# A change to a kernel

A Trainium2 kernel in raw Bass. Each change is traced through the code before it is run; then its result is given, and at the end why.

## The inputs

From the reference program:

~~~python
kernel_name = 'mk_vit_tower_cls_d1_tok_img1024_r4_9d7a92'
~~~

The reference program's inputs, by name, type and shape:

~~~text
x: float32 [64, 96, 96, 3]
cls_tok: float32 [1, 1, 256]
L0_tok_W_proj: float32 [256, 768]
L0_tok_b_proj: float32 [256]
L0_tok_pos_emb: float32 [36, 256]
L0_attn_W_qkv: float32 [256, 768]
L0_attn_b_qkv: float32 [768]
L0_attn_W_out: float32 [256, 256]
L0_attn_b_out: float32 [256]
L0_ffn_w1: float32 [1024, 256]
L0_ffn_conv_w: float32 [1024, 1, 3]
L0_ffn_conv_b: float32 [1024]
L0_ffn_w2: float32 [256, 1024]
~~~

## The kernel

This version passes the check below. Parts that the changes do not touch are left out, as marked.

~~~python
from contextlib import ExitStack
import numpy as np
import concourse.bass as bass
from concourse import mybir
F32 = mybir.dt.float32
BF16 = mybir.dt.bfloat16
ALU = mybir.AluOpType
ACT = mybir.ActivationFunctionType
AX = mybir.AxisListType
IMAGES, SIDE, CHANNELS = 64, 96, 3
PATCH = 16
GRID = SIDE // PATCH
TOKENS = GRID * GRID + 1
E = 256
HEADS = 16
DH = E // HEADS
HIDDEN = 1024
PATCH_DIM = PATCH * PATCH * CHANNELS
STRIP = PATCH * CHANNELS
# ... lines 20 to 25 stand in the diff
GROUPS = IMAGES // GI
GT = GI * TOKENS
HALF = GT // 2
HI = GI // 2
TILES = -(-GT // P)
ROWS = [min(P, GT - t * P) for t in range(TILES)]
BAND = GI * GRID
PC = PATCH_DIM // P
EC = E // P
HC = HIDDEN // P
PAIRS = GI // 2
SPAN = 64 + TOKENS
HH = HEADS // 2
TRI = 3
TK = TRI * TOKENS
NTRI = -(-HEADS // TRI)
DV = DH + 1
PITCH = TOKENS + 1
BANK = 512
# ... lines 45 to 78 stand in the diff
    ctx = ExitStack()
    with ctx:
        def sb(name, shape, dt=F32):
            return ctx.enter_context(nc.sbuf_tensor(name, shape, dt))
        def sem(name):
            return ctx.enter_context(nc.semaphore(name))
        cst = sb("cst", [P, C_ALL])
        ident, ones = cst[:, C_ID:C_ID + P], cst[:, C_ONE:C_ONE + P]
        identb = sb("identb", [P, P], BF16)
        wpT = sb("wpT", [P, PC, E])
        wqkv = sb("wqkv", [P, EC, 3 * E])
        wout = sb("wout", [P, EC, E])
        t1 = sb("t1", [P, EC, HIDDEN], BF16)
        t2 = sb("t2", [P, HC, E], BF16)
        bqk = sb("bqk", [P, 4])
        bv = sb("bv", [P, E])
        bo = sb("bo", [P, E])
        cw = sb("cw", [P, HC, 3])
        cb = sb("cb", [P, HC])
        table = sb("table", [P, TILES, E])
        wstat = sb("wstat", [P, 12])
        xr = sb("xr", [BAND, GRID, PATCH_DIM])
        patT = sb("patT", [P, PC, GT])
        h0 = sb("h0", [P, TILES, E])
# ... lines 103 to 116 stand in the diff
        PTW = NTRI * SPAN
        pT = region[:, 3 * GT:3 * GT + 2 * PTW].rearrange("p (s j q) -> p s j q", s=2, j=NTRI)
        o_tok = region[:, 3 * GT + 2 * PTW:3 * GT + 2 * PTW + 2 * E].rearrange("p (s e) -> p s e", s=2)
        assert 3 * GT + 2 * PTW + 2 * E <= HC * GT
        mxb = sb("mxb", [P, 2, HEADS])
        recb = sb("recb", [P, 2, HEADS])
        oT = xlnT
        h1 = sb("h1", [P, TILES, E])
        st2 = sb("st2", [P, TILES, 6])
# ... lines 126 to 131 stand in the diff
        rbc = sb("rbc", [P, GT])
        hs = sb("hs", [P, 2, GI * PITCH + 2])
        acc = sb("acc", [P, 3, GT])
        amax = sb("amax", [P, GT])
# ... lines 136 to 147 stand in the diff
        held = sem("held")
        vscr = nc.dram_tensor("vscr", [GT, E], F32).ap()
        tscr = nc.dram_tensor("tscr", [GT, E], F32).ap()
        S = {name: sem(name) for name in PER_GROUP}
        def upto(name, g, n=None):
            k = PER_GROUP[name]
            return g * k + (k if n is None else n) + CREDIT.get(name, 0)
        ld_cst, ld_wp, ld_w, ld_small, ld_tab, ld_w12 = (sem(n) for n in (
            "ld_cst", "ld_wp", "ld_w", "ld_small", "ld_tab", "ld_w12"))
        tab_sum, tab_stored, tab_loaded, tab_zero = (sem(n) for n in ("tab_sum", "tab_stored", "tab_loaded", "tab_zero"))
# ... lines 158 to 164 stand in the diff
        for s in range(PAIRS + 3):
            MID += [(k, s - d) for k, d in (("scores", 0), ("turn_probs", 1), ("values", 2), ("turn_out", 3))
# ... lines 167 to 180 stand in the diff
                if 0 <= c - 1 < HC:
                    order.append(("conv", c - 1))
                if 0 <= c - 2 < HC:
# ... lines 184 to 196 stand in the diff
                    if name in steps:
                        steps[name](g + 1 if name in FRONT_STEPS else g, i)
            play(FRONT0, -1)
            if "setup_end" in steps:
                steps["setup_end"]()
# ... lines 202 to 210 stand in the diff
            def load_x(g):
                for wp in range(GRID):
                    sp.dma_start(xr[:, wp, :].rearrange("p (i k) -> p i k", i=PATCH), x_v[g, wp])\
                        .then_inc(S["x_loaded"], 16)
            sp.dma_start(wp_raw, w_proj.rearrange("(m p) k -> p m k", p=P)).then_inc(ld_wp, 16)
            load_x(0)
            sp.dma_start(wqkv[:, :, :], w_qkv.rearrange("(m p) n -> p m n", p=P)).then_inc(ld_w, 16)
            sp.dma_start(wout[:, :, :], w_out.rearrange("(m p) n -> p m n", p=P)).then_inc(ld_w, 16)
            sp.dma_start(w1_raw.rearrange("p (c k) -> p c k", c=HC), w1.rearrange("(c p) k -> p c k", p=P))\
# ... lines 220 to 246 stand in the diff
        @block.gpsimd
# ... lines 248 to 265 stand in the diff
            def norm1(g, t):
# ... lines 267 to 307 stand in the diff
            act.dma_start(pt37[0:1, 0, :], cls_tok.rearrange("a b e -> (a b) e")).then_inc(ld_tab, 16)
            act.dma_start(pt37[1:TOKENS, 0, :], pos).then_inc(ld_tab, 16)
            act.dma_start(pt37[1:TOKENS, 1, :],
                          b_proj.rearrange("(a e) -> a e", a=1).to_broadcast([TOKENS - 1, E])).then_inc(ld_tab, 16)
            act.dma_start(bqk[:, :], b_qkv[0:2 * E].rearrange("(m p) -> p m", p=P),
                          allow_slow_non_contiguous=True).then_inc(ld_small, 16)
            act.dma_start(bv[:, :], b_qkv[2 * E:3 * E].rearrange("(a e) -> a e", a=1).to_broadcast([P, E]))\
                .then_inc(ld_small, 16)
            act.dma_start(bo[:, :], b_out.rearrange("(a e) -> a e", a=1).to_broadcast([P, E])).then_inc(ld_small, 16)
            act.dma_start(cw[:, :, :], conv_w.rearrange("(c p) a k -> p c (a k)", p=P)).then_inc(ld_small, 16)
            act.dma_start(cb[:, :], conv_b.rearrange("(c p) -> p c", p=P), allow_slow_non_contiguous=True).then_inc(ld_small, 32)
            act.wait_ge(tab_sum, 1)
            act.dma_start(tscr.rearrange("(b n) e -> n b e", n=TOKENS),
                          pt37[:, 0:1, :].to_broadcast([TOKENS, GI, E])).then_inc(tab_stored, 16)
# ... lines 322 to 325 left out
            act.dma_start(table[0:ROWS[-1], TILES - 1, :], tscr[full:GT]).then_inc(tab_loaded, 16)
            for k in range(3):
                act.wait_ge(wpt_filled, k + 1)
# ... lines 329 to 346 stand in the diff
                               bank(4 + t % 2)[:, 0:2 * P].rearrange("p (m q) -> p m q", m=2)[:, :, 0:r], ACT.Copy)\
                    .then_inc(S["xnt_evac"], 1)
            def qk(g, i):
                n, m = QK[i]
                act.wait_ge(S["qk_filled"], upto("qk_filled", g, i + 1))
                dst = qT if m < 2 else kT
                act.activation(dst[:, m % 2, n * HALF:(n + 1) * HALF], bank(4 + i % 2)[:, 0:HALF], ACT.Identity,
                               bias=bqk[:, m:m + 1]).then_inc(S["qk_evac"], 1)
            def scores(g, p):
                act.wait_ge(S["sub"], upto("sub", g, p + 1))
                act.activation(probs[0:SPAN, p % 3], probs[0:SPAN, p % 3], ACT.Exp).then_inc(S["probs"], 1)
            def turn_probs(g, p):
                act.wait_ge(S["pt_filled"], upto("pt_filled", g, p + 1))
                if p >= 2:
                    act.wait_ge(S["av_filled"], upto("av_filled", g, p - 1))
                act.activation(pT[0:TK, p % 2].rearrange("p (a j) q -> p a j q", a=2),
                               bank(4, 2)[0:TK].rearrange("p (a c) -> p a c", a=2)[:, :, 0:3 * SPAN]
                               .rearrange("p a (j q) -> p a j q", j=3), ACT.Copy).then_inc(S["pt_evac"], 1)
# ... lines 365 to 382 left out
            def turn_quant(g, t):
                r = ROWS[t]
                act.wait_ge(S["q1t_filled"], upto("q1t_filled", g, t + 1))
                act.activation(q1T[:, :, t * P:t * P + r],
                               bank(6 + t % 2)[:, 0:P].bitcast(BF16).rearrange("p (m q) -> p m q", m=2)[:, :, 0:r],
                               ACT.Copy).then_inc(S["q1t_evac"], 1)
# ... lines 389 to 394 left out
            def row_scale1(g, t):
                row_scale(g, t, "rb_filled", small2[:, 5, :], "dg1")
            def rbc_copy(g, _):
                act.wait_ge(S["rb_filled"], upto("rb_filled", g))
                act.activation(rbc[:, :], bank(4, 2)[:, 0:GT], ACT.Copy).then_inc(S["rbc"], 1)
            def hidden(g, c):
# ... lines 401 to 403 left out
                act.activation(acc[:, c % 3].rearrange("p (b n) -> p b n", b=GI), taps(c, 1), ACT.Identity,
# ... lines 405 to 408 left out
                act.wait_ge(S["u"], upto("u", g, c + 1))
                act.activation(acc[:, c % 3], u[:, c], ACT.Abs).then_inc(S["mag"], 1)
            def row_scale2(g, t):
# ... lines 412 to 418 stand in the diff
        def _(pe):
            def transpose(dst, src):
                n = src.shape[0]
                idt = ident if src.dtype == F32 else identb
                return pe.transpose(dst, src, idt[0:n, 0:n])
            pe.wait_ge(ld_cst, 16)
            pe.wait_ge(ld_wp, 16)
            for k in range(3):
                for a in range(2):
                    for m in range(EC):
# ... lines 429 to 431 left out
                ins.then_inc(wpt_filled, 1)
            def pixels(g, f):
# ... lines 434 to 436 left out
                if f >= 2:
                    pe.wait_ge(S["xt_evac"], upto("xt_evac", g, f - 1))
                for k in range(3):
                    ins = transpose(bank(4 + f % 2)[:, k * BAND:(k + 1) * BAND],
                                    xr[:, 3 * w + k, c * P:(c + 1) * P])
                ins.then_inc(S["xt_filled"], 1)
            def patch(g, t):
                if t == 0:
                    pe.wait_ge(wpt_ready, 3)
                    pe.wait_ge(S["xt_evac"], upto("xt_evac", g))
                if t >= 2:
                    pe.wait_ge(S["h0_added"], upto("h0_added", g, t - 1))
                r = ROWS[t]
                for c in range(PC):
# ... lines 451 to 463 stand in the diff
                if i == 0:
                    pe.wait_ge(ld_w, 32)
                    pe.wait_ge(S["xnt_evac"], upto("xnt_evac", g))
                if i >= 2:
                    pe.wait_ge(S["qk_evac"], upto("qk_evac", g, i - 1))
                for k in range(EC):
                    ins = pe.matmul(bank(4 + i % 2)[:, 0:HALF], wqkv[:, k, m * P:(m + 1) * P],
                                    xlnT[:, k, n * HALF:(n + 1) * HALF], start=(k == 0), stop=(k == EC - 1))
                ins.then_inc(S["qk_filled"], 1)
            def vals(g, t):
                r = ROWS[t]
                if t == 0:
                    pe.wait_ge(S["h0_added"], upto("h0_added", g))
                if t >= 2:
                    pe.wait_ge(S["v_ready"], upto("v_ready", g, t - 1))
                for k in range(EC):
                    ins = pe.matmul(bank(6 + t % 2)[0:r, 0:E], xlnT[:, k, t * P:t * P + r], wqkv[:, k, 2 * E:3 * E],
                                    start=(k == 0), stop=(k == EC - 1))
                ins.then_inc(S["v_filled"], 1)
            def sbank(p):
                return 2 * ((p + 1) % 2)
# ... lines 485 to 492 stand in the diff
                    pe.wait_ge(S["sub"], upto("sub", g, p - 1))
                for m in range(EC):
                    for i in range(2):
                        img = 2 * p + i
                        w = 64 if i == 0 else TOKENS
                        ins = pe.matmul(bank(sbank(p) + m)[64 * i:64 * i + w, 0:HALF],
                                        qT[:, m, img * TOKENS:img * TOKENS + w],
                                        kb[:, m, img].rearrange("p h k -> p (h k)"), start=True, stop=True)
                ins.then_inc(S["s_filled"], 1)
            def turn_probs(g, p):
                pe.wait_ge(S["probs"], upto("probs", g, p + 1))
                if p >= 1:
                    pe.wait_ge(S["pt_evac"], upto("pt_evac", g, p))
                flat = probs[:, p % 3].rearrange("p h k -> p (h k)")
                for j in range(NTRI):
                    a = triple_start(j) * TOKENS
                    ins = transpose(bank(4 + j // 3)[0:TK, (j % 3) * SPAN:(j % 3 + 1) * SPAN], flat[0:SPAN, a:a + TK])
# ... lines 510 to 517 stand in the diff
                for j in range(NTRI):
                    h, n = TRI * j, min(TRI, HEADS - TRI * j)
                    for i in range(2):
# ... lines 521 to 527 stand in the diff
                pe.wait_ge(S["o_ready"], upto("o_ready", g, p + 1))
                if p >= 1:
                    pe.wait_ge(S["ot_evac"], upto("ot_evac", g, p))
                for m in range(EC):
                    ins = transpose(bank(7)[:, m * P:m * P + SPAN], o_tok[0:SPAN, p % 2, m * P:(m + 1) * P])
                ins.then_inc(S["ot_filled"], 1)
            def project(g, t):
                r = ROWS[t]
                if t == 0:
                    pe.wait_ge(S["ot_evac"], upto("ot_evac", g))
                    pe.wait_ge(S["sub"], upto("sub", g))
                if t >= 4:
                    pe.wait_ge(S["h1"], upto("h1", g, t - 3))
# ... lines 541 to 558 left out
            def row_scale1(g, t):
                row_scale(g, t, 4, "dg1", "rb_filled")
            def hidden(g, c):
                if c == 0:
                    pe.wait_ge(S["q1t_evac"], upto("q1t_evac", g))
                    pe.wait_ge(S["h1"], upto("h1", g))
                if c >= 2:
                    pe.wait_ge(S["hs"], upto("hs", g, c - 1))
                for n in range(2):
                    for k in range(EC):
                        ins = pe.matmul(bank(2 * (c % 2) + n)[:, 0:HALF], t1[:, k, c * P:(c + 1) * P],
                                        q1T[:, k, n * HALF:(n + 1) * HALF], start=(k == 0), stop=(k == EC - 1))
                ins.then_inc(S["g_filled"], 1)
            def turn_max(g, _):
                pe.wait_ge(S["amax"], upto("amax", g))
                for t in range(TILES):
                    ins = transpose(bank(0, 2)[0:ROWS[t], t * P:(t + 1) * P], amax[:, t * P:t * P + ROWS[t]])
# ... lines 576 to 590 stand in the diff
                pe.matmul(bank(0)[:, 0:2], ones, wstat[:, 0:2], start=True, stop=True).then_inc(w_tot, 1)
                pe.wait_ge(tern, 2)
                pe.wait_ge(identb_ready, 1)
                for m in range(EC):
                    for c in range(HC):
                        ins = transpose(bank(1 + m).bitcast(BF16)[:, c * P:(c + 1) * P],
                                        tern1[:, c * E + m * P:c * E + (m + 1) * P])
                    ins.then_inc(ternT_filled, 1)
                for half in range(2):
                    if half == 1:
                        pe.wait_ge(w_step, 3)
                    for c in range(HC // 2):
                        for m in range(EC):
                            ins = transpose(bank([3, 0][half]).bitcast(BF16)[:, (2 * c + m) * P:(2 * c + m + 1) * P],
# ... lines 605 to 625 stand in the diff
                    dve.wait_ge(tab_loaded, 32)
                dve.wait_ge(S["patch_filled"], upto("patch_filled", g, t + 1))
                dve.tensor_tensor(h0[0:r, t, :], bank(6 + t % 2)[0:r, 0:E], table[0:r, t, :], ALU.add)\
                    .then_inc(S["h0_added"], 1)
                dve.wait_ge(S["h0_added"], upto("h0_added", g, t + 1))
                dve.bn_stats(st1[0:r, t, :], h0[0:r, t, :]).then_inc(S["stats1"], 1)
                dve.wait_ge(S["stats1"], upto("stats1", g, t + 1))
                dve.sem_inc(held, 1)
                dve.bn_aggr(mv1[0:r, t, :], st1[0:r, t, :]).then_inc(S["mv1"], 1)
            def norm1(g, t):
# ... lines 636 to 651 stand in the diff
                    .rearrange("p m (h k) -> p m h k", h=HH)
            def scores(g, p):
                dve.wait_ge(S["s_filled"], upto("s_filled", g, p + 1))
                mx = mxb[0:SPAN, p % 2, :].rearrange("p (m h) -> p m h", m=2)
                dve.tensor_reduce(mx, sview(p), AX.X, ALU.max).then_inc(S["mx"], 1)
                dve.wait_ge(S["mx"], upto("mx", g, p + 1))
                if p >= 3:
                    dve.wait_ge(S["pt_filled"], upto("pt_filled", g, p - 2))
                dst = probs[0:SPAN, p % 3].rearrange("p (m h) k -> p m h k", m=2)
                dve.tensor_tensor(dst, sview(p), mx.unsqueeze(3).to_broadcast([SPAN, 2, HH, TOKENS]),
                                  ALU.subtract).then_inc(S["sub"], 1)
            def values(g, p):
                dve.wait_ge(S["av_filled"], upto("av_filled", g, p + 1))
                av = bank(6)[0:SPAN, 0:HEADS * DV].rearrange("p (h d) -> p h d", d=DV)
                dve.reciprocal(recb[0:SPAN, p % 2, :], av[:, :, DH]).then_inc(S["rec"], 1)
                dve.wait_ge(S["rec"], upto("rec", g, p + 1))
                if p >= 2:
                    dve.wait_ge(S["ot_filled"], upto("ot_filled", g, p - 1))
                dve.tensor_tensor(o_tok[0:SPAN, p % 2].rearrange("p (h d) -> p h d", d=DH), av[:, :, 0:DH],
                                  recb[0:SPAN, p % 2, :].unsqueeze(2).to_broadcast([SPAN, HEADS, DH]), ALU.mult)\
                    .then_inc(S["o_ready"], 1)
            def project(g, t):
# ... lines 674 to 676 left out
                if t == 0:
                    dve.wait_ge(S["out_stored"], upto("out_stored", g, 0))
                dve.tensor_tensor(h1[0:r, t, :], bank(t % 4)[0:r, 0:E], h0[0:r, t, :], ALU.add)\
                    .then_inc(S["h1"], 1)
                dve.wait_ge(S["h1"], upto("h1", g, t + 1))
                dve.bn_stats(st2[0:r, t, :], h1[0:r, t, :]).then_inc(S["stats2"], 1)
                dve.wait_ge(S["stats2"], upto("stats2", g, t + 1))
                dve.sem_inc(held, 1)
                dve.bn_aggr(mv2[0:r, t, :], st2[0:r, t, :]).then_inc(S["mv2"], 1)
            def norm2(g, t):
                r = ROWS[t]
                if t == 0:
                    dve.wait_ge(S["rstd2"], upto("rstd2", g))
                dve.tensor_scalar(xn2[0:r, t, :], h1[0:r, t, :], mv2[0:r, t, 0:1], small2[0:r, 1, t:t + 1],
                                  ALU.subtract, ALU.mult).then_inc(S["xn2"], 1)
                dve.wait_ge(S["xn2"], upto("xn2", g, t + 1))
                dve.tensor_reduce(small2[0:r, 2, t:t + 1], xn2[0:r, t, :], AX.X, ALU.max,
                                  apply_absolute_value=True).then_inc(S["am2"], 1)
            def quant_scales(g, sm, top, a, names, wcol):
# ... lines 696 to 702 left out
                dve.tensor_scalar(sm[:, a + 2, :], sm[:, a + 4, :], QUANT_MAX, None, ALU.mult).then_inc(S[sc], 1)
# ... lines 704 to 713 left out
            def hidden(g, c):
# ... lines 715 to 721 left out
                dst = taps(c, 1).rearrange("p (n b) k -> p n b k", n=2)
                dve.tensor_tensor(dst, src, rbc[:, :].rearrange("p (n b k) -> p n b k", n=2, b=HI), ALU.mult)\
                    .then_inc(S["hs"], 1)
            def conv(g, c):
                a = acc[:, c % 3].rearrange("p (b n) -> p b n", b=GI)
                dve.wait_ge(S["acc0"], upto("acc0", g, c + 1))
                dve.scalar_tensor_tensor(out=a, in0=taps(c, 0), scalar=cw[:, c, 0:1], in1=a,
                                         op0=ALU.mult, op1=ALU.add).then_inc(S["acc1"], 1)
                dve.wait_ge(S["acc1"], upto("acc1", g, c + 1))
                dve.scalar_tensor_tensor(out=a, in0=taps(c, 2), scalar=cw[:, c, 2:3], in1=a,
                                         op0=ALU.mult, op1=ALU.add).then_inc(S["acc2"], 1)
# ... lines 733 to 738 left out
            def scale2(g, _):
# ... lines 740 to 749 left out
                dve.reciprocal(small3[:, 2, :], small3[:, 1, :]).then_inc(S["inv2"], 1)
# ... lines 751 to 753 left out
                dve.tensor_scalar(small3[:, 2, :], small3[:, 2, :], QUANT_MAX, None, ALU.mult)\
                    .then_inc(S["sc2"], 1)
            def quant2(g, c):
                if c == 0:
                    dve.wait_ge(S["sb_filled"], upto("sb_filled", g))
                dve.tensor_tensor(u[:, c], u[:, c], bank(2, 2)[:, 0:GT], ALU.mult).then_inc(S["us"], 1)
                if c >= 1:
                    round2(g, c - 1)
                if c == HC - 1:
                    round2(g, c)
# ... lines 764 to 775 stand in the diff
                        .then_inc(w_abs, 1)
                dve.wait_ge(w_tot, 1)
                dve.tensor_scalar(wstat[:, 4:6], bank(0)[:, 0:2], 1.0 / (HIDDEN * E), QUANT_EPS,
                                  ALU.mult, ALU.max).then_inc(w_step, 1)
# ... lines 780 to 783 left out
                for k, (raw, t) in enumerate(((w1_raw, tern1), (w2_raw, tern2))):
                    dve.tensor_scalar(raw, raw, wstat[:, 6 + k:7 + k], ROUND, ALU.mult, ALU.add)\
                        .then_inc(w_step, 1)
                    n += 1
                    dve.wait_ge(w_step, n)
# ... lines 789 to 794 stand in the diff
                    dve.tensor_copy(t1[:, m, :], bank(1 + m).bitcast(BF16)).then_inc(ternT_ready, 1)
                for half in range(2):
                    dve.wait_ge(ternT_filled, 3 + half)
                    dve.tensor_copy(t2[:, 4 * half:4 * half + 4, :].rearrange("p c e -> p (c e)"),
# ... lines 799 to 805 stand in the diff
    import concourse.bacc as _bacc
    from concourse.bass_utils import run_bass_kernel_spmd as _run
# ... lines 808 to 813 left out
    args.append(nc.dram_tensor("out_0_dram", (IMAGES, TOKENS, E), F32, kind="ExternalOutput").ap())
# ... lines 815 to 817 left out
~~~

## The check

Each version is built for the chip and then run in the instruction-level simulator with its race detector on. The run must end, and the outputs must be finite and agree with the reference within bounds. A version can fail by a data race, a semaphore race, a deadlock, NaN or inf, wrong values, a read of memory that it has not written, or a refusal by the build. The simulator fills memory that was never written with NaN and refuses most reads of bytes that still belong to an earlier tile.

## Change 1, to the kernel above

~~~diff
--- before.py
+++ after.py
@@ -20,6 +20,7 @@
 LN_EPS = 1e-5
 QUANT_EPS = 1e-5
 QUANT_MAX = 127.0
+ATTN_SCALE = E ** -0.5
 ROUND = 12582912.0
 P = 128
 GI = 16
@@ -45,34 +46,29 @@
 XFILLS = 2 * PC
 QFILLS = 8
 C_ID, C_ONE = 0, P
-C_MASK = 2 * P
-C_VM = C_MASK + HH
-C_ALL = C_VM + HEADS * DV
+C_SUM = 2 * P
+C_ALL = C_SUM + HEADS
 def triple_start(j):
     return min(TRI * j, HEADS - TRI)
+def slot(h):
+    return h - triple_start(h // TRI)
 def constants():
     c = np.zeros((P, C_ALL), np.float32)
     c[:, C_ID:C_ID + P] = np.eye(P)
     c[:, C_ONE:C_ONE + P] = 1.0
-    for p in range(P):
-        c[p, C_MASK + p // DH] = 1.0
     for h in range(HEADS):
-        block = h // TRI
-        slot = h - triple_start(block)
-        rows = slice(slot * TOKENS, (slot + 1) * TOKENS)
-        c[rows, C_VM + h * DV:C_VM + h * DV + DH] = 1.0 / DH
-        c[rows, C_VM + h * DV + DH] = 1.0
+        c[slot(h) * TOKENS:(slot(h) + 1) * TOKENS, C_SUM + h] = 1.0
     return c
 PER_GROUP = dict(
     x_loaded=16 * GRID, xt_filled=XFILLS, xt_evac=XFILLS, patch_filled=TILES, h0_added=TILES,
     stats1=TILES, mv1=TILES, var1=1, rstd1=1, xn1=TILES, h0b=TILES, xnt_filled=TILES, xnt_evac=TILES,
-    qk_filled=QFILLS, qk_evac=QFILLS, kb=2, v_filled=TILES, v_ready=TILES, v_stored=32, vrep=16 * TRI,
-    s_filled=PAIRS, mx=PAIRS, sub=PAIRS, probs=PAIRS, pt_filled=PAIRS, pt_evac=PAIRS, vblk=PAIRS,
+    qk_filled=QFILLS, qk_evac=QFILLS, kb=2 * 16 * HEADS, v_filled=TILES, v_ready=TILES, v_stored=32, vblk=16 * HEADS,
+    s_filled=PAIRS, mx=PAIRS, sub=PAIRS, probs=PAIRS, pt_filled=PAIRS, pt_evac=PAIRS,
     av_filled=PAIRS, rec=PAIRS, o_ready=PAIRS, ot_filled=PAIRS, ot_evac=PAIRS,
     op_filled=TILES, h1=TILES, stats2=TILES, mv2=TILES, var2=1, rstd2=1, xn2=TILES, am2=TILES,
     clip1=1, inv1=1, sc1=1, q1s=TILES, q1=TILES, q1t_filled=TILES, q1t_evac=TILES, dg1=TILES, rb_filled=TILES,
     rbc=1, g_filled=HC, hs=HC, acc0=HC, acc1=HC, acc2=HC, u=HC, mag=HC, amax=HC, amt_filled=1, am3=2, clip2=1, inv2=1,
-    sc2=1, dg2=TILES, sb_filled=TILES, us=HC, q2=HC, y_filled=TILES, out_ready=TILES, out_stored=16 * TILES,
+    sc2=1, dg2=TILES, sb_filled=TILES, us=HC, q2=HC, y_filled=HC, out_ready=TILES, out_stored=16 * TILES,
 )
 CREDIT = dict(out_ready=1, out_stored=1)
 def build(nc, x, cls_tok, w_proj, b_proj, pos, w_qkv, b_qkv, w_out, b_out, w1, conv_w, conv_b, w2, consts, out):
@@ -103,14 +99,12 @@
         st1 = sb("st1", [P, TILES, 6])
         mv1 = sb("mv1", [P, TILES, 2])
         small1 = sb("small1", [P, 3, TILES])
-        xn1 = sb("xn1", [P, 2, E])
         xlnT = sb("xlnT", [P, EC, GT])
         qT = sb("qT", [P, EC, GT])
         kT = sb("kT", [P, EC, GT])
         kb = sb("kb", [P, EC, GI, HH, TOKENS])
         v = sb("v", [P, TILES, E])
-        vrep = sb("vrep", [TK, GI, E])
-        vblk = sb("vblk", [TK, 2, 2, HEADS, DV])
+        vblk = sb("vblk", [TK, GI, HEADS, DV])
         region = sb("region", [P, HC * GT])
         u = region[:, :].rearrange("p (c n) -> p c n", c=HC)
         probs = region[:, 0:3 * GT].rearrange("p (s h k) -> p s h k", s=3, h=HEADS)
@@ -126,6 +120,7 @@
         mv2 = sb("mv2", [P, TILES, 2])
         small2 = sb("small2", [P, 7, TILES])
         xn2 = sb("xn2", [P, TILES, E])
+        xn1 = xn2
         q1 = sb("q1", [P, 2, E], BF16)
         q1T = sb("q1T", [P, EC, GT], BF16)
         diag = sb("diag", [P, 2, P])
@@ -136,12 +131,12 @@
         small3 = sb("small3", [P, 4, TILES])
         q2 = sb("q2", [P, HC, GT], BF16)
         pt37 = xn2[0:TOKENS, 0:2, :]
-        wp_raw = kb[:, 0, :, :, :].rearrange("p a b c -> p (a b c)")[:, 0:2 * PATCH_DIM]\
-            .rearrange("p (m k) -> p m k", m=2)
+        q2_flat = q2[:, :, :].rearrange("p c n -> p (c n)")
+        wp_raw = q2_flat.bitcast(F32)[:, 0:2 * PATCH_DIM].rearrange("p (m k) -> p m k", m=2)
         w1_raw = region[:, 0:HC * E]
         w2_raw = region[:, HC * E:2 * HC * E]
-        tern1 = q2[:, :, :].rearrange("p c n -> p (c n)")[:, 0:HC * E]
-        tern2 = q2[:, :, :].rearrange("p c n -> p (c n)")[:, HC * E:2 * HC * E]
+        tern1 = q2_flat[:, 0:HC * E]
+        tern2 = q2_flat[:, HC * E:2 * HC * E]
         ps = ctx.enter_context(nc.psum_tensor("ps", [P, 8 * BANK], F32))
         def bank(b, n=1):
             return ps[:, b * BANK:(b + n) * BANK]
@@ -158,7 +153,7 @@
         cleared, wpt_filled, wpt_ready = sem("cleared"), sem("wpt_filled"), sem("wpt_ready")
         w_abs, w_tot, w_step, tern, ternT_filled, ternT_ready = (sem(n) for n in (
             "w_abs", "w_tot", "w_step", "tern", "ternT_filled", "ternT_ready"))
-        identb_ready, vones = sem("identb_ready"), sem("vones")
+        identb_ready, vones, bv_scaled = sem("identb_ready"), sem("vones"), sem("bv_scaled")
         x_v = x.rearrange("(g b) (hp i) (wp j) c -> g wp (b hp) i (j c)", b=GI, i=PATCH, j=PATCH)
         out_v = out.rearrange("(g b) n e -> g (b n) e", b=GI)
         MID = []
@@ -167,14 +162,14 @@
                     if 0 <= s - d < PAIRS]
         MID += [("project", t) for t in range(TILES)]
         def back_order(with_front):
-            f = [("pixels", i) for i in range(XFILLS)] + [("patch", 0), ("patch", 1)]
-            order = [("rstd2", 0)] + (f if with_front else [])
+            first = [("pixels", i) for i in range(XFILLS)] + [("patch", 0), ("patch", 1)]
+            front = {0: [("patch", 2)], 1: [("patch", 3)], 2: [("patch", 4), ("rstd1", 0)],
+                     3: [("norm1", t) for t in range(TILES)], 4: [("turn1", t) for t in range(TILES)],
+                     5: [("qk", 0), ("qk", 1)], 6: [("qk", 2), ("qk", 3)], 7: [("qk", 4), ("qk", 5)],
+                     8: [("qk", 6), ("qk", 7)]}
+            order = [("rstd2", 0)] + (first if with_front else [])
             order += [("norm2", t) for t in range(TILES)] + [("scale1", 0)]
             order += [("quant1", t) for t in range(TILES)] + [("row_scale1", t) for t in range(TILES)] + [("rbc", 0)]
-            front = {1: [("patch", 2)], 2: [("patch", 3)], 3: [("patch", 4), ("rstd1", 0)],
-                     4: [("norm1", t) for t in range(TILES)],
-                     5: [("qk", i) for i in range(0, 4)], 6: [("qk", i) for i in range(4, 8)],
-                     7: [("vals", t) for t in range(TILES)]}
             for c in range(HC + 2):
                 if c < HC:
                     order.append(("hidden", c))
@@ -184,13 +179,20 @@
                     order.append(("absmax", c - 2))
                 if with_front:
                     order += front.get(c, [])
-            order += [("turn_max", 0), ("scale2", 0)] + [("row_scale2", t) for t in range(TILES)]
-            order += [("quant2", c) for c in range(HC)] + [("down", t) for t in range(TILES)]
+            order += [("turn_max", 0), ("scale2", 0)]
+            if with_front:
+                order += [("vals", t) for t in range(3)]
+            order += [("row_scale2", t) for t in range(TILES)]
+            if with_front:
+                order += [("vals", t) for t in range(3, TILES)]
+            order += [("quant2", c) for c in range(HC)] + [("down", c) for c in range(HC)]
+            order += [("result", t) for t in range(TILES)]
             return order
         FRONT0 = [("pixels", i) for i in range(XFILLS)] + [("patch", t) for t in range(TILES)] + [("rstd1", 0)]\
-            + [("norm1", t) for t in range(TILES)] + [("qk", i) for i in range(QFILLS)]\
+            + [("norm1", t) for t in range(TILES)] + [("turn1", t) for t in range(TILES)]\
+            + [("qk", i) for i in range(QFILLS)]\
             + [("vals", t) for t in range(TILES)]
-        FRONT_STEPS = {"pixels", "patch", "rstd1", "norm1", "qk", "vals"}
+        FRONT_STEPS = {"pixels", "patch", "rstd1", "norm1", "turn1", "qk", "vals"}
         def run(engine, steps):
             def play(order, g):
                 for name, i in order:
@@ -202,9 +204,11 @@
             with engine.Fori(0, GROUPS - 1) as g:
                 play(MID + back_order(True), g)
             play(MID + back_order(False), GROUPS - 1)
-        QK = [(n, m) for n in range(2) for m in (2, 3, 0, 1)]
+        QK = [(n, m) for m0 in (2, 0) for n in range(2) for m in (m0, m0 + 1)]
         def taps(c, k):
             return hs[:, c % 2, k:k + GI * PITCH].rearrange("p (b n) -> p b n", b=GI)[:, :, 0:TOKENS]
+        def down_at(t):
+            return bank([0, 1, 6][t // 2])[:, (t % 2) * E:(t % 2 + 1) * E]
         block = ctx.enter_context(nc.Block())
         @block.sync
         def _(sp):
@@ -220,27 +224,43 @@
                 .then_inc(ld_w12, 16)
             sp.dma_start(w2_raw.rearrange("p (m k) -> p m k", m=EC), w2.rearrange("(m p) k -> p m k", p=P))\
                 .then_inc(ld_w12, 16)
-            def values(g):
+            def keys(g, first):
+                if not first:
+                    sp.wait_ge(S["s_filled"], upto("s_filled", g, 0))
+                for n in range(2):
+                    sp.wait_ge(S["qk_evac"], upto("qk_evac", g, 2 * n + 2))
+                    for m in range(EC):
+                        for h in range(HH):
+                            rows = slice(h * DH, (h + 1) * DH)
+                            sp.dma_start(kb[rows, m, n * HI:(n + 1) * HI, h, :],
+                                         kT[rows, m, n * HALF:(n + 1) * HALF].rearrange("p (b k) -> p b k", b=HI))\
+                                .then_inc(S["kb"], 16)
+            def values(g, first):
                 sp.wait_ge(S["v_ready"], upto("v_ready", g))
                 full = (TILES - 1) * P
                 sp.dma_start(vscr[0:full].rearrange("(t p) e -> p t e", p=P), v[:, 0:TILES - 1, :])\
                     .then_inc(S["v_stored"], 16)
                 sp.dma_start(vscr[full:GT], v[0:ROWS[-1], TILES - 1, :]).then_inc(S["v_stored"], 16)
+                if not first:
+                    sp.wait_ge(S["av_filled"], upto("av_filled", g, 0))
                 sp.wait_ge(S["v_stored"], upto("v_stored", g))
-                for j in range(TRI):
-                    sp.dma_start(vrep[j * TOKENS:(j + 1) * TOKENS, :, :],
-                                 vscr.rearrange("(b k) e -> k b e", k=TOKENS)).then_inc(S["vrep"], 16)
+                for h in range(HEADS):
+                    sp.dma_start(vblk[slot(h) * TOKENS:(slot(h) + 1) * TOKENS, :, h, 0:DH],
+                                 vscr[:, h * DH:(h + 1) * DH].rearrange("(b k) d -> k b d", k=TOKENS))\
+                        .then_inc(S["vblk"], 16)
             def outputs(g):
                 for t in range(TILES):
                     sp.wait_ge(S["out_ready"], upto("out_ready", g, t + 1))
                     sp.dma_start(out_v[g, t * P:t * P + ROWS[t]], h1[0:ROWS[t], t, :])\
                         .then_inc(S["out_stored"], 16)
-            values(0)
+            sp.wait_ge(cleared, 9)
+            keys(0, True)
+            values(0, True)
             with sp.Fori(0, GROUPS - 1) as g:
                 sp.wait_ge(S["xt_filled"], upto("xt_filled", g))
                 load_x(g + 1)
-                sp.wait_ge(S["vblk"], upto("vblk", g))
-                values(g + 1)
+                keys(g + 1, False)
+                values(g + 1, False)
                 outputs(g)
             outputs(GROUPS - 1)
             sp.wait_ge(S["out_stored"], upto("out_stored", GROUPS - 1))
@@ -248,18 +268,20 @@
         def _(pool):
             for dst in (mv1[:, :, :], mv2[:, :, :], small2[:, :, :], small3[:, :, :]):
                 pool.memset(dst, 1.0).then_inc(cleared, 1)
+            pool.memset(patT[:, :, :], 0.0).then_inc(cleared, 1)
+            pool.memset(small1[:, 2, :], -0.5).then_inc(cleared, 1)
+            pool.memset(vblk[:, :, :, :], 0.0).then_inc(cleared, 1)
+            pool.memset(kb[:, :, :, :, :], 0.0).then_inc(cleared, 1)
             pool.memset(hs[:, :, :], 0.0).then_inc(cleared, 1)
-            pool.memset(patT[:, :, :], 0.0).then_inc(cleared, 1)
             pool.wait_ge(ld_cst, 16)
-            for s in range(2):
-                for i in range(2):
-                    pool.tensor_scalar(vblk[:, s, i, :, DH:DV],
-                                       cst[0:TK, C_VM:C_ALL].rearrange("p (h d) -> p h d", d=DV)[:, :, DH:DV],
-                                       1.0, None, ALU.mult).then_inc(vones, 1)
+            pool.wait_ge(cleared, 9)
+            pool.tensor_scalar(vblk[:, :, :, DH],
+                               cst[0:TK, C_SUM:C_ALL].unsqueeze(1).to_broadcast([TK, GI, HEADS]),
+                               1.0, 0.0, ALU.mult, ALU.add).then_inc(vones, 1)
             def rstd1(g, _):
                 pool.wait_ge(S["mv1"], upto("mv1", g))
                 pool.sem_inc(held, 1)
-                pool.tensor_scalar(small1[:, 0, :], mv1[:, :, 1], LN_EPS, None, ALU.add).then_inc(S["var1"], 1)
+                pool.tensor_scalar(small1[:, 0, :], mv1[:, :, 1], LN_EPS, 0.0, ALU.add, ALU.add).then_inc(S["var1"], 1)
                 pool.wait_ge(S["var1"], upto("var1", g))
                 pool.tensor_tensor(small1[:, 1, :], small1[:, 0, :], small1[:, 2, :], ALU.pow)\
                     .then_inc(S["rstd1"], 1)
@@ -267,41 +289,15 @@
                 r = ROWS[t]
                 pool.wait_ge(S["xn1"], upto("xn1", g, t + 1))
                 pool.tensor_tensor(h0[0:r, t, :], h0[0:r, t, :], bo[0:r, :], ALU.add).then_inc(S["h0b"], 1)
-            def qk(g, i):
-                if i % 4 != 3:
-                    return
-                n = i // 4
-                pool.wait_ge(S["qk_evac"], upto("qk_evac", g, 4 * n + 2))
-                pool.sem_inc(held, 1)
-                for m in range(EC):
-                    for h in range(HH):
-                        ins = pool.tensor_scalar(
-                            kb[:, m, n * HI:(n + 1) * HI, h, :],
-                            kT[:, m, n * HALF:(n + 1) * HALF].rearrange("p (b k) -> p b k", b=HI),
-                            cst[:, C_MASK + h:C_MASK + h + 1], None, ALU.mult)
-                ins.then_inc(S["kb"], 1)
-            def scores(g, p):
-                if p == 0:
-                    pool.wait_ge(S["vrep"], upto("vrep", g))
-                if p >= 2:
-                    pool.wait_ge(S["av_filled"], upto("av_filled", g, p - 1))
-                mask = cst[0:TK, C_VM:C_ALL].rearrange("p (h d) -> p h d", d=DV)[:, :, 0:DH]
-                for i in range(2):
-                    ins = pool.tensor_tensor(vblk[:, p % 2, i, :, 0:DH],
-                                             vrep[:, 2 * p + i, :].rearrange("p (h d) -> p h d", d=DH),
-                                             mask, ALU.mult)
-                ins.then_inc(S["vblk"], 1)
             def rstd2(g, _):
                 pool.wait_ge(S["mv2"], upto("mv2", g))
                 pool.sem_inc(held, 1)
-                pool.tensor_scalar(small2[:, 0, :], mv2[:, :, 1], LN_EPS, None, ALU.add).then_inc(S["var2"], 1)
+                pool.tensor_scalar(small2[:, 0, :], mv2[:, :, 1], LN_EPS, 0.0, ALU.add, ALU.add).then_inc(S["var2"], 1)
                 pool.wait_ge(S["var2"], upto("var2", g))
                 pool.tensor_tensor(small2[:, 1, :], small2[:, 0, :], small1[:, 2, :], ALU.pow)\
                     .then_inc(S["rstd2"], 1)
-            pool.memset(small1[:, 2, :], -0.5).then_inc(cleared, 1)
-            pool.wait_ge(cleared, 7)
             pool.wait_ge(ld_small, 16 * 6)
-            run(pool, dict(rstd1=rstd1, norm1=norm1, qk=qk, scores=scores, rstd2=rstd2))
+            run(pool, dict(rstd1=rstd1, norm1=norm1, rstd2=rstd2))
         @block.scalar
         def _(act):
             act.dma_start(cst[:, :], consts).then_inc(ld_cst, 16)
@@ -329,18 +325,16 @@
                 act.activation(wpT[:, 2 * k:2 * k + 2, :], bank(k).rearrange("p (c e) -> p c e", c=2), ACT.Copy)\
                     .then_inc(wpt_ready, 1)
             act.wait_ge(ld_small, 16 * 6)
-            act.wait_ge(cleared, 6)
+            act.wait_ge(cleared, 9)
             def pixels(g, f):
                 c, w = divmod(f, 2)
                 act.wait_ge(S["xt_filled"], upto("xt_filled", g, f + 1))
                 dst = patT[:, c, :].rearrange("p (b n) -> p b n", b=GI)[:, :, 1:TOKENS]\
                     .rearrange("p b (h w) -> p w b h", w=GRID)
-                for k in range(3):
-                    ins = act.activation(dst[:, 3 * w + k],
-                                         bank(4 + f % 2)[:, k * BAND:(k + 1) * BAND].rearrange("p (b h) -> p b h", b=GI),
-                                         ACT.Copy)
-                ins.then_inc(S["xt_evac"], 1)
-            def norm1(g, t):
+                act.activation(dst[:, 3 * w:3 * w + 3],
+                               bank(4 + f % 2)[:, 0:3 * BAND].rearrange("p (w b h) -> p w b h", w=3, b=GI),
+                               ACT.Copy).then_inc(S["xt_evac"], 1)
+            def turn1(g, t):
                 act.wait_ge(S["xnt_filled"], upto("xnt_filled", g, t + 1))
                 r = ROWS[t]
                 act.activation(xlnT[:, :, t * P:t * P + r],
@@ -412,7 +406,7 @@
                 if t == 0:
                     act.wait_ge(S["sc2"], upto("sc2", g))
                 row_scale(g, t, "sb_filled", small3[:, 2, :], "dg2")
-            run(act, dict(pixels=pixels, norm1=norm1, qk=qk, scores=scores, turn_probs=turn_probs,
+            run(act, dict(pixels=pixels, turn1=turn1, qk=qk, scores=scores, turn_probs=turn_probs,
                           turn_out=turn_out, quant1=quant1, row_scale1=row_scale1, rbc=rbc_copy, hidden=hidden,
                           conv=conv, row_scale2=row_scale2))
         @block.tensor
@@ -451,13 +445,13 @@
                     ins = pe.matmul(bank(6 + t % 2)[0:r, 0:E], patT[:, c, t * P:t * P + r], wpT[:, c, :],
                                     start=(c == 0), stop=(c == PC - 1))
                 ins.then_inc(S["patch_filled"], 1)
-            def norm1(g, t):
+            def turn1(g, t):
                 r = ROWS[t]
                 pe.wait_ge(S["xn1"], upto("xn1", g, t + 1))
                 if t >= 2:
                     pe.wait_ge(S["xnt_evac"], upto("xnt_evac", g, t - 1))
                 for m in range(EC):
-                    ins = transpose(bank(4 + t % 2)[:, m * P:m * P + r], xn1[0:r, t % 2, m * P:(m + 1) * P])
+                    ins = transpose(bank(4 + t % 2)[:, m * P:m * P + r], xn1[0:r, t, m * P:(m + 1) * P])
                 ins.then_inc(S["xnt_filled"], 1)
             def qk(g, i):
                 n, m = QK[i]
@@ -485,8 +479,8 @@
             def scores(g, p):
                 if p == 0:
                     pe.wait_ge(S["qk_evac"], upto("qk_evac", g))
-                if p % 4 == 0:
-                    pe.wait_ge(S["kb"], upto("kb", g, 1 + p // 4))
+                if p % (PAIRS // 2) == 0:
+                    pe.wait_ge(S["kb"], upto("kb", g, (1 + 2 * p // PAIRS) * 16 * HEADS))
                 if p == 1:
                     pe.wait_ge(S["out_ready"], upto("out_ready", g, 0))
                 if p >= 2:
@@ -510,8 +504,9 @@
                 ins.then_inc(S["pt_filled"], 1)
             def values(g, p):
                 pe.wait_ge(S["pt_evac"], upto("pt_evac", g, p + 1))
-                pe.wait_ge(S["vblk"], upto("vblk", g, p + 1))
                 if p == 0:
+                    pe.wait_ge(vones, 1)
+                    pe.wait_ge(S["vblk"], upto("vblk", g))
                     pe.wait_ge(S["v_ready"], upto("v_ready", g))
                 if p >= 1:
                     pe.wait_ge(S["o_ready"], upto("o_ready", g, p))
@@ -521,7 +516,7 @@
                         w = 64 if i == 0 else TOKENS
                         ins = pe.matmul(bank(6)[64 * i:64 * i + w, h * DV:(h + n) * DV],
                                         pT[0:TK, p % 2, j, 64 * i:64 * i + w],
-                                        vblk[:, p % 2, i, h:h + n, :].rearrange("p h d -> p (h d)"),
+                                        vblk[:, 2 * p + i, h:h + n, :].rearrange("p h d -> p (h d)"),
                                         start=True, stop=True)
                 ins.then_inc(S["av_filled"], 1)
             def turn_out(g, p):
@@ -576,15 +571,12 @@
                 ins.then_inc(S["amt_filled"], 1)
             def row_scale2(g, t):
                 row_scale(g, t, 2, "dg2", "sb_filled")
-            def down(g, t):
-                r = ROWS[t]
-                if t == 0:
-                    pe.wait_ge(S["q2"], upto("q2", g))
-                if t >= 2:
-                    pe.wait_ge(S["out_ready"], upto("out_ready", g, t - 1))
-                for c in range(HC):
-                    ins = pe.matmul(bank(t % 2)[0:r, 0:E], q2[:, c, t * P:t * P + r], t2[:, c, :],
-                                    start=(c == 0), stop=(c == HC - 1))
+            def down(g, c):
+                pe.wait_ge(S["q2"], upto("q2", g, c + 1))
+                for t in range(TILES):
+                    r = ROWS[t]
+                    ins = pe.matmul(down_at(t)[0:r], q2[:, c, t * P:t * P + r], t2[:, c, :],
+                                    start=(c == 0 and t % 2 == 0), stop=(c == HC - 1), skip_group_check=True)
                 ins.then_inc(S["y_filled"], 1)
             def setup_end():
                 pe.wait_ge(w_abs, 2)
@@ -605,21 +597,23 @@
                                             tern2[:, m * HIDDEN + (half * 4 + c) * P:m * HIDDEN + (half * 4 + c + 1) * P])
                     ins.then_inc(ternT_filled, 1)
                 pe.wait_ge(ternT_ready, 4)
-            run(pe, dict(pixels=pixels, patch=patch, norm1=norm1, qk=qk, vals=vals, scores=scores,
+            run(pe, dict(pixels=pixels, patch=patch, qk=qk, vals=vals, scores=scores,
                          turn_probs=turn_probs, values=values, turn_out=turn_out, project=project, quant1=quant1,
-                         row_scale1=row_scale1, hidden=hidden, turn_max=turn_max, row_scale2=row_scale2, down=down,
+                         turn1=turn1, row_scale1=row_scale1, hidden=hidden, turn_max=turn_max, row_scale2=row_scale2, down=down,
                          setup_end=setup_end))
         @block.vector
         def _(dve):
             dve.memset(wstat[:, 2:3], 0.0).then_inc(S["out_ready"], 1)
             dve.memset(wstat[:, 3:4], 0.0).then_inc(S["out_stored"], 1)
-            dve.wait_ge(cleared, 7)
+            dve.wait_ge(cleared, 9)
             dve.wait_ge(ld_cst, 16)
             dve.tensor_copy(identb[:, :], ident).then_inc(identb_ready, 1)
             dve.memset(pt37[0:1, 1, :], 0.0).then_inc(tab_zero, 1)
             dve.wait_ge(tab_zero, 1)
             dve.wait_ge(ld_tab, 48)
             dve.tensor_tensor(pt37[:, 0, :], pt37[:, 0, :], pt37[:, 1, :], ALU.add).then_inc(tab_sum, 1)
+            dve.wait_ge(ld_small, 16 * 6)
+            dve.tensor_scalar(bv[:, :], bv[:, :], ATTN_SCALE, None, ALU.mult).then_inc(bv_scaled, 1)
             def patch(g, t):
                 r = ROWS[t]
                 if t == 0:
@@ -636,16 +630,17 @@
                 r = ROWS[t]
                 if t == 0:
                     dve.wait_ge(S["rstd1"], upto("rstd1", g))
-                if t >= 2:
-                    dve.wait_ge(S["xnt_filled"], upto("xnt_filled", g, t - 1))
-                dve.tensor_scalar(xn1[0:r, t % 2, :], h0[0:r, t, :], mv1[0:r, t, 0:1], small1[0:r, 1, t:t + 1],
+                dve.tensor_scalar(xn1[0:r, t, :], h0[0:r, t, :], mv1[0:r, t, 0:1], small1[0:r, 1, t:t + 1],
                                   ALU.subtract, ALU.mult).then_inc(S["xn1"], 1)
             def vals(g, t):
                 r = ROWS[t]
                 if t == 0 and not (isinstance(g, int) and g == 0):
                     dve.wait_ge(S["v_stored"], upto("v_stored", g, 0))
+                if t == 0:
+                    dve.wait_ge(bv_scaled, 1)
                 dve.wait_ge(S["v_filled"], upto("v_filled", g, t + 1))
-                dve.tensor_tensor(v[0:r, t, :], bank(6 + t % 2)[0:r, 0:E], bv[0:r, :], ALU.add)\
+                dve.scalar_tensor_tensor(out=v[0:r, t, :], in0=bank(6 + t % 2)[0:r, 0:E], scalar=ATTN_SCALE,
+                                         in1=bv[0:r, :], op0=ALU.mult, op1=ALU.add)\
                     .then_inc(S["v_ready"], 1)
             def sview(p):
                 return bank(2 * ((p + 1) % 2), 2)[0:SPAN].rearrange("p (m c) -> p m c", m=2)[:, :, 0:HALF]\
@@ -764,12 +759,14 @@
             def round2(g, c):
                 dve.wait_ge(S["us"], upto("us", g, c + 1))
                 dve.tensor_scalar(q2[:, c], u[:, c], ROUND, ROUND, ALU.add, ALU.subtract).then_inc(S["q2"], 1)
-            def down(g, t):
-                r = ROWS[t]
-                dve.wait_ge(S["y_filled"], upto("y_filled", g, t + 1))
-                dve.scalar_tensor_tensor(out=h1[0:r, t, :], in0=bank(t % 2)[0:r, 0:E], scalar=small3[0:r, 3, t:t + 1],
+            def result(g, t):
+                r = ROWS[t]
+                if t == 0:
+                    dve.wait_ge(S["y_filled"], upto("y_filled", g))
+                dve.scalar_tensor_tensor(out=h1[0:r, t, :], in0=down_at(t)[0:r], scalar=small3[0:r, 3, t:t + 1],
                                          in1=h1[0:r, t, :], op0=ALU.mult, op1=ALU.add).then_inc(S["out_ready"], 1)
             def setup_end():
+                dve.wait_ge(ld_small, 16 * 6)
                 dve.wait_ge(ld_w12, 32)
                 for k, raw in enumerate((w1_raw, w2_raw)):
                     dve.tensor_reduce(wstat[:, k:k + 1], raw, AX.X, ALU.add, apply_absolute_value=True)\
@@ -789,6 +786,7 @@
                     dve.tensor_scalar(raw, raw, ROUND, 1.0, ALU.subtract, ALU.min).then_inc(w_step, 1)
                     n += 1
                     dve.wait_ge(w_step, n)
+                    dve.wait_ge(wpt_filled, 3)
                     dve.tensor_scalar(t, raw, -1.0, None, ALU.max).then_inc(tern, 1)
                 for m in range(EC):
                     dve.wait_ge(ternT_filled, m + 1)
@@ -799,7 +797,7 @@
                                     bank([3, 0][half]).bitcast(BF16)).then_inc(ternT_ready, 1)
             run(dve, dict(patch=patch, norm1=norm1, vals=vals, scores=scores, values=values, project=project,
                           norm2=norm2, scale1=scale1, quant1=quant1, hidden=hidden, conv=conv, absmax=absmax,
-                          scale2=scale2, quant2=quant2, down=down, setup_end=setup_end))
+                          scale2=scale2, quant2=quant2, result=result, setup_end=setup_end))
 _INS = ['x', 'cls_tok', 'L0_tok_W_proj', 'L0_tok_b_proj', 'L0_tok_pos_emb', 'L0_attn_W_qkv', 'L0_attn_b_qkv',
         'L0_attn_W_out', 'L0_attn_b_out', 'L0_ffn_w1', 'L0_ffn_conv_w', 'L0_ffn_conv_b', 'L0_ffn_w2']
 def kernel(**inputs):
~~~

### Trace

1. Hunks in order.
- Constants: `ATTN_SCALE`; masks give way to `C_SUM`; `slot(h)` is added. Counts: `cleared` waits become 9, `kb=512`, `vblk=256`, `y_filled=8`; `vrep` is gone.
- Buffers: `vrep` and the old `xn1` are removed, `vblk` becomes [111,16,16,17], `xn1 = xn2`, and `wp_raw` moves into `q2`.
- Order: `turn1` is split from `norm1`, `vals` moves behind `scale2`, `down` runs per c, and `result` is added. `QK` makes K first.
- SP: `keys` and `values` build `kb` and `vblk` by DMA.
- Pool: new memsets and the ones column; `qk` and `scores` are dropped.
- ACT: one evacuation per pixel fill; `turn1`.
- PE: new waits on `kb`, `vblk`, `vones`; `down` goes into banks 0, 1, 6.
- DVE: scaled `bv` and `v`, `result`, and a `wpt_filled` wait before `tern`.

2. Scale. The old value mask was 1/DH = 1/16; `E ** -0.5` is also 1/16. `v` becomes psum/16 + bv/16, with `bv` scaled once after `ld_small` reaches 96 (16*4+32) and gated by `bv_scaled`. The ones column stays 1.0. The values agree.

3. Clears. Pool issues four small memsets, then `patT`, `small1`, `vblk`, `kb`, `hs`: nine. `sp.wait_ge(cleared, 9)` precedes the first `kb` DMA. The ones column is written after Pool's own wait for 9, and PE waits `vones` before values. Its bytes (column 16) are disjoint from the DMA's `0:DH`.

4. Space and `wp_raw`. `vblk` grows by 13056 bytes per partition while `vrep` (16384) and `xn1` (2048) go, so the total shrinks. `q2` holds 8*592 = 4736 bf16 = 2368 words, and `wp_raw` needs 1536. Does `tern` overwrite it before the transposes read it? `dve.wait_ge(wpt_filled, 3)` comes before the write.

5. `xn1 = xn2`. In FRONT0, `pt37` lives in xn2 tiles 0 and 1. DVE `patch` waits `tab_loaded` 32 before `norm1`, and the table comes from `tscr`; the wait between store and load is in left-out lines. In the loop `norm1` runs at c=3, after PE's `hidden(0)` waited for all `q1t_evac`, so xn2's quantising readers are finished. The next `norm2` follows PE's turn1 through the project chain. Nothing is left open there.

6. `turn1` and `qk` banks. `turn1` t=0,1 take banks 4,5, and t≥2 waits `xnt_evac` t-1. `xn1` comes after DVE's hidden steps. `qk` i=0 waits all five evacuations, and i≥2 waits for i-1. The `QK` list is (0,2),(0,3),(1,2),(1,3),(0,0),(0,1),(1,0),(1,1): K half 0 is complete at `qk_evac` 2, half 1 at 4, Q at 8.

7. Pixels. Destination [P,3,16,6] has steps 1, 37, 6; the source is 288 contiguous words as (w b h). The same elements move in one legal instruction.

8. `down`. TILES=5, rows 128,128,128,128,80. Banks: t0,t1 in 0; t2,t3 in 1; t4 in 6. At c=0, t=0 starts and clears the bank's bits over all four quadrants; t=1 without start finds its columns clear and overwrites, later c add. This is the disjoint-columns idiom of the Trainium skill's PSUM page. Is bank 6 still being read from `vals(4)`? DVE performs it before any `quant2`, and PE waits `q2`. Banks 0 and 1 were read by `scale2`, also before `q2`. The next group's scores(0) uses banks 2,3; scores(1) waits `out_ready` before banks 0,1 and before values(0) in bank 6. `result` waits all eight `y_filled`.

9. `vals` placement. PE vals 0 and 1 need banks 6,7, released through `h0_added`, and vals 2 waits `v_ready` of vals 0; DVE vals follow scale2 in the same order. Row scaling needs only ACT's `dg2` after `sc2`. No wait cycle arises. SP's order keys, values, outputs matches the production order K, v, out.

10. `vblk` and `vscr`. Sixteen DMAs of 16 make 256, and PE values(0) waits the whole total. Head 15 has triple start 13, slot 2, rows 74..110, matching j=5. The removed `sp.wait_ge(S["vblk"], ...)`: can `vscr` be rewritten while it is still being read? The store waits `v_ready(g+1)`, which descends from PE after it waited vblk(g). `if not first` waits `av_filled` for all of g before vblk is overwritten.

11. `kb` DMAs. For n=0 SP waits `qk_evac` 2 and issues 2*8 = 16 DMAs, each +16: 256. For n=1 it waits 4 and issues another 16 on the same semaphore: 512. No SP wait for the first 256 stands between them. The overwrite side is closed by `s_filled` at upto(g,0), and kT's reuse by PE's later wait for 512.

12. The read side. PE scores: `pe.wait_ge(S["kb"], upto("kb", g, (1 + 2 * p // PAIRS) * 16 * HEADS))`. At p=0 it is 256, at p=4 it is 512. Does 256 prove that the n=0 DMAs have landed? At p=0 PE has also waited `qk_evac` 8, and that is well after SP may issue n=1. So up to 32 DMAs can be in flight. The DMA page of the Trainium skill says completion is not FIFO per issuing engine, and that two in-flight DMAs sharing a semaphore let the later one's engine increments fill the earlier one's count. It also says HWDGE posts unused-engine increments immediately: a 16-partition slice may give all 16 engines, but each finishes independently. For example, 15 of the first half's DMAs plus one from n=1 give 256 while one head block of `kb` is still unwritten for images 0..7.

13. Does another line order it? `qk_evac` covers ACT's writes to kT and qT, not these copies into `kb`. `s_filled` is PE's own past. Nothing waits for the n=0 group alone. For g=0 the missing block would be the memset zeros, later the previous group's keys. The printed multi-DMA waits elsewhere (among them `v_stored`, `vblk`, `ld_w`, `ld_small`, `tab_loaded`) all take full totals. At p=4 the full 512 is sound.

14. Weighing. Arithmetic, banks, capacity and setup order hold. The one fault found is the halfway threshold on `kb`, met by increments of either half. It stands at the first scores of group 0. It is a semaphore ambiguity first, with a possible data race on `kb` behind it; a detector that treats one queue's DMAs as ordered would let it through, leaving some chance of passing. The forecast is a semaphore race at the p=0 wait on `kb`.

Verdict before the run: it fails with a semaphore race (chance of passing: 35 in 100).

### Result

The version failed with a semaphore race.

~~~text
SemaphoreRace: PE (I-1093) waits for semaphore $116 kb >= 256, which can be met by SP (I-65) (incremented it to 16), SP (I-66) (incremented it to 32), SP (I-67) (incremented it to 48), SP (I-68) (incremented it to 64), SP (I-69) (incremented it to 80), SP (I-70) (incremented it to 96), SP (I-71) (incremented it to 112), SP (I-72) (incremented it to 128), SP (I-73) (incremented it to 144), SP (I-74) (incremented it to 160), SP (I-75) (incremented it to 176), SP (I-76) (incremented it to 192), SP (I-77) (incremented it to 208), SP (I-78) (incremented it to 224), SP (I-79) (incremented it to 240), SP (I-80) (incremented it to 256) and also by SP (I-82) (incremented it to 272), SP (I-83) (incremented it to 288), SP (I-84) (incremented it to 304), SP (I-85) (incremented it to 320), SP (I-86) (incremented it to 336), SP (I-87) (incremented it to 352), SP (I-88) (incremented it to 368), SP (I-8
~~~

## Trying a fix

Steps 11 to 13 found it: PE (I-1093) waits for `kb >= 256`, which SP's I-65 to I-80 reach, yet I-82 onward (272, 288, ...; the list is cut) also count. A repair needs a separate count per half, keeping the early start at p=0.

~~~diff
--- before.py
+++ after.py
@@ -63,5 +63,6 @@
     x_loaded=16 * GRID, xt_filled=XFILLS, xt_evac=XFILLS, patch_filled=TILES, h0_added=TILES,
     stats1=TILES, mv1=TILES, var1=1, rstd1=1, xn1=TILES, h0b=TILES, xnt_filled=TILES, xnt_evac=TILES,
-    qk_filled=QFILLS, qk_evac=QFILLS, kb=2 * 16 * HEADS, v_filled=TILES, v_ready=TILES, v_stored=32, vblk=16 * HEADS,
+    qk_filled=QFILLS, qk_evac=QFILLS, kb0=16 * HEADS, kb1=16 * HEADS,
+    v_filled=TILES, v_ready=TILES, v_stored=32, vblk=16 * HEADS,
     s_filled=PAIRS, mx=PAIRS, sub=PAIRS, probs=PAIRS, pt_filled=PAIRS, pt_evac=PAIRS,
     av_filled=PAIRS, rec=PAIRS, o_ready=PAIRS, ot_filled=PAIRS, ot_evac=PAIRS,
@@ -235,5 +236,5 @@
                             sp.dma_start(kb[rows, m, n * HI:(n + 1) * HI, h, :],
                                          kT[rows, m, n * HALF:(n + 1) * HALF].rearrange("p (b k) -> p b k", b=HI))\
-                                .then_inc(S["kb"], 16)
+                                .then_inc(S[f"kb{n}"], 16)
             def values(g, first):
                 sp.wait_ge(S["v_ready"], upto("v_ready", g))
@@ -481,5 +482,6 @@
                     pe.wait_ge(S["qk_evac"], upto("qk_evac", g))
                 if p % (PAIRS // 2) == 0:
-                    pe.wait_ge(S["kb"], upto("kb", g, (1 + 2 * p // PAIRS) * 16 * HEADS))
+                    half = f"kb{2 * p // PAIRS}"
+                    pe.wait_ge(S[half], upto(half, g))
                 if p == 1:
                     pe.wait_ge(S["out_ready"], upto("out_ready", g, 0))
~~~

Each half has sixteen DMAs of 16, so 256 on `kb0` or `kb1` needs all of its own. The next group's increments follow `s_filled`, hence both waits. One semaphore is added, though the total is not printed. PE still waits for both halves before kT is reused. The main risk is a second fault that the first one hid, in the `vblk` DMAs, the aliased `xn1` or the shared banks of `down`. Chance of passing: 83 in 100.

The patched version passed the check.

The run confirms that separate full totals on `kb0` and `kb1` satisfy the check; the patched version was not run on a chip. The patch cures the fault, adds no wait and gives up nothing but one more semaphore: p=0 still needs the first half alone. The second fault that the forecast feared in `vblk`, `xn1` or `down` did not show. A separate count per half is not the only repair, as the try has it: an SP wait between the halves for the first half's running total on `kb` would order the second batch after the counted increments, and p=0 would still need the first half alone.

## Why change 1 failed

The rule comes from the DMA page of the Trainium skill: when further copies on a semaphore may be in flight beside the counted ones, an intermediate total does not identify which have landed.

In the kernel before the change Pool incremented `kb` by 1 on the last instruction of each half, so 1 and 2 were met in order.

On a chip. A chip could be harmed (not run). Each copy spans 16 partitions, so k = 16. Fifteen engines at 17 increments and one at 1 also sum to 256, and that lagging engine's 15 other pieces may be missing from `kb`.

The trace in hindsight. Steps 11 and 12 decided it, and their counts hold.

Step 12's example is false: "15 of the first half's DMAs plus one from n=1 give 256 while one head block of `kb` is still unwritten". With k = 16, a copy that has posted all 16 increments proves that every engine's earlier writes landed, since each increment is strongly ordered on its engine. The true case is uneven engines: 15*17 + 1 = 256. The finding stands.

The first result settles step 14's doubt about whether the checker treats one queue's copies as ordered for this wait: it does not. Step 5 (the `tscr` store-to-load wait), step 8 (`scale2` reading banks 0 and 1) and step 9 (`dg2`) rested partly on left-out lines; the patched version passed with those lines as they were.

To carry over. When compute that signalled halves by ordered increments becomes batches of DMAs on one semaphore, check every wait on it, above all one below the full total: if the next batch is ordered neither after that wait nor after all the increments that the wait counts, its increments can meet it.
